# A change to a kernel

A Trainium2 kernel in raw Bass. Each change is traced through the code before it is run; then its result is given, and at the end why.

## The inputs

From the reference program:

~~~python
kernel_name = 'mk_sandwich_d4_jaxref_r8_ea86f2'
~~~

The reference program's inputs, by name, type and shape:

~~~text
L0_attn_x: float32 [8, 512, 128]
L0_attn_wq_w: float32 [128, 128]
L0_attn_wq_b: float32 [128]
L0_attn_wk_w: float32 [128, 128]
L0_attn_wk_b: float32 [128]
L0_attn_wv_w: float32 [128, 128]
L0_attn_wv_b: float32 [128]
L0_attn_wo_w: float32 [128, 128]
L0_attn_wo_b: float32 [128]
L0_attn_qn_w: float32 [8]
L0_attn_kn_w: float32 [8]
L0_ffn_w1_w: float32 [512, 128]
L0_ffn_w1_s: float32 [512]
L0_ffn_w2_w: float32 [512, 128]
L0_ffn_w2_s: float32 [512]
L0_ffn_h1_w: float32 [512, 512]
L0_ffn_h1_s: float32 [512]
L0_ffn_h2_w: float32 [512, 512]
L0_ffn_h2_s: float32 [512]
L0_ffn_w3_w: float32 [128, 512]
L0_ffn_w3_s: float32 [128]
L1_attn_W_qkv: float32 [384, 128]
L1_attn_b_qkv: float32 [384]
L1_ffn_norm_scale: float32 [128]
L1_ffn_gate_w: float32 [32, 128]
L1_ffn_gate_b: float32 [32]
L1_ffn_w1: float32 [32, 256, 128]
L1_ffn_b1: float32 [32, 256]
L1_ffn_w2: float32 [32, 128, 128]
L1_ffn_b2: float32 [32, 128]
L2_attn_norm_in_w: float32 [128]
L2_attn_conv_w: float32 [128, 1, 4]
L2_attn_conv_b: float32 [128]
L2_attn_q_w: float32 [128, 1024]
L2_attn_k_w: float32 [128, 1024]
L2_attn_v_w: float32 [128, 1024]
L2_attn_out_w: float32 [1024, 128]
L2_attn_alpha_w: float32 [128, 1024]
L2_attn_alpha_b: float32 [1024]
L2_attn_beta_w: float32 [128, 16]
L2_attn_beta_b: float32 [16]
L2_attn_head_norm_w: float32 [16, 64]
L2_attn_u1_w: float32 [128, 64]
L2_attn_u1_b: float32 [64]
L2_attn_u2_w: float32 [64, 128]
L2_attn_u2_b: float32 [128]
L2_attn_ff_norm_w: float32 [128]
L2_attn_ff_w1: float32 [128, 512]
L2_attn_ff_w3: float32 [128, 512]
L2_attn_ff_w2: float32 [512, 128]
L2_ffn_ln_w: float32 [128]
L2_ffn_Wg: float32 [128, 8]
L2_ffn_bg: float32 [8]
L2_ffn_W1a: float32 [8, 128, 512]
L2_ffn_b1a: float32 [8, 512]
L2_ffn_W1b: float32 [8, 128, 512]
L2_ffn_b1b: float32 [8, 512]
L2_ffn_W2: float32 [8, 512, 128]
L2_ffn_b2: float32 [8, 128]
L3_attn_Wq: float32 [128, 128]
L3_attn_bq: float32 [128]
L3_attn_Wdown: float32 [128, 32]
L3_attn_bdown: float32 [32]
L3_attn_Wup: float32 [32, 256]
L3_attn_bup: float32 [256]
L3_attn_Wout: float32 [128, 128]
L3_attn_bout: float32 [128]
L3_ffn_Wg: float32 [128, 8]
L3_ffn_gamma: float32 [8, 128]
L3_ffn_beta: float32 [8, 128]
L3_ffn_W1: float32 [8, 128, 512]
L3_ffn_b1: float32 [8, 512]
L3_ffn_W2: float32 [8, 512, 128]
L3_ffn_b2: float32 [8, 128]
~~~

## The kernel

This version passes the check below. Parts that the changes do not touch are left out, as marked.

~~~python
from contextlib import ExitStack
import numpy as np
import concourse.bass as bass
from concourse import mybir
F32 = mybir.dt.float32
I32 = mybir.dt.int32
ALU = mybir.AluOpType
ACT = mybir.ActivationFunctionType
AX = mybir.AxisListType
STAGES = (0, 1, 2, 3, 4, 5, 6, 7)
B, L, D = 8, 512, 128
P = 128
TB = L // P
# ... lines 14 to 22 left out
    def link(self, ins):
        ins.then_inc(self.sem, 1)
        self.n += 1
        self.eng.wait_ge(self.sem, self.n)
class Core:
    def __init__(self, nc, ctx, A):
        self.nc, self.A = nc, A
        sb = lambda n, s: ctx.enter_context(nc.sbuf_tensor(n, s, F32))
# ... lines 31 to 41 left out
        self.psum = ctx.enter_context(nc.psum_tensor("psum", [P, 8, L], F32))
        self.ps = [self.psum[:, i, :] for i in range(8)]
# ... lines 44 to 51 left out
class Stage:
# ... lines 53 to 56 left out
        core.stage_ctx, core.stage_tag, core.tokens = self.ctx, tag, {}
    def sb(self, name, shape, dt=F32):
        return self.ctx.enter_context(self.c.nc.sbuf_tensor(f"{self.tag}_{name}", shape, dt))
# ... lines 60 to 69 left out
def flat(ap):
    return ap.rearrange("p a b -> p (a b)")
class Norm:
    def __init__(self, st, name, eps, rms=False):
        self.st, self.eps, self.rms = st, eps, rms
# ... lines 75 to 109 left out
    def __init__(self, st, inner=None, eps=0.0, gamma=None, both=False, static=False):
        self.st, self.inner, self.gamma, self.both = st, inner, gamma, both
# ... lines 112 to 210 left out
        self.st = st
# ... lines 212 to 224 left out
def stage_ffn0(core):
    st = Stage(core, "f0")
# ... lines 227 to 235 left out
    ready = [s(f"bank{i}_ready") for i in range(4)]
    free = [s(f"bank{i}_free") for i in range(4)]
# ... lines 238 to 421 left out
        self.sb = [-(-((n * L * topk + E * (blk - 1)) // blk) // self.BPS) for n in batches]
# ... lines 423 to 434 left out
class Twice:
# ... lines 436 to 447 left out
    def pool_rstd(self, g, ch, b):
        at = slice(b * TB, (b + 1) * TB)
        g.wait_ge(self.var_ready, b + 1)
        g.tensor_scalar(self.var[:, at, 0], self.mv[:, at, 1], LN_EPS, None, ALU.add)
        ch.link(g.tensor_scalar(self.var[:, at, 1], self.mv[:, at, 1], 1.0 + self.eps, LN_EPS * self.eps, ALU.mult, ALU.add))
        g.tensor_tensor(self.rstd[:, at, :], self.var[:, at, :], self.c.mhalf[:, 0:2 * TB].rearrange("p (t a) -> p t a", a=2),
# ... lines 454 to 460 left out
def stage_routed(core, tag, inner, eps, residual, kind):
    st = Stage(core, tag)
# ... lines 463 to 468 left out
    tiles = [n * TB for n in pl.batches]
# ... lines 470 to 478 left out
    ones = st.sb("ones", [P, P])
# ... lines 480 to 512 left out
    T_, Y_, R_, C_ = 4, 5, 6, 7
# ... lines 514 to 522 left out
    def at(g, tick):
# ... lines 524 to 541 left out
    with nc.Block() as block:
# ... lines 543 to 614 left out
        def _(pe):
            turned_rows, turned, experts = [0], [0], [None]
            def turn(b, early=False):
# ... lines 618 to 622 left out
                bank = T_ + b % 2 if early else T_
                src = acc if relu else y2
                for t in range(TB):
                    r = pe.transpose(c.ps[bank][:, t * P:(t + 1) * P], src[:, b * TB + t, :], c.ident[:])
# ... lines 627 to 637 left out
            def ranks(g):
# ... lines 639 to 642 left out
                pe.matmul(c.ps[C_][:, 0:tiles[g] * E], ones[:], sel[:, 0:tiles[g], :].rearrange("p t e -> p (t e)"),
# ... lines 644 to 667 left out
            def up(u):
# ... lines 669 to 682 left out
                for i, done in ((0, a_ps), (1, b_ps)):
# ... lines 684 to 687 left out
                    r.then_inc(done, 1)
# ... lines 689 to 723 left out
            for u in range(NU):
                g = pl.group(u // FC)
                for j in range(pl.batches[g]):
                    b = pl.b0[g] + j
                    if u == at(g, 1 + 3 * j):
                        combine_t(b)
                    if u == at(g, 2 + 3 * j):
                        base(b)
                if g + 2 < G:
                    for j in range(pl.batches[g + 2]):
                        b = pl.b0[g + 2] + j
                        if u == at(g, 2 + 2 * j):
                            turn(b)
                        if u == at(g, 3 + 2 * j):
                            logits(b)
                    if u == at(g, last_logits(g) + 3):
# ... lines 740 to 745 left out
        def _(a):
            def turned(b, early=False):
# ... lines 748 to 750 left out
                bank = T_ + b % 2 if early else T_
                a.activation(xTs[:, b % 2, :], c.ps[bank], ACT.Identity, scale=1.0 if relu else gamma[:, 0:1]).then_inc(xT_ready, 1)
# ... lines 753 to 755 left out
            def combine_t(b):
# ... lines 757 to 759 left out
                a.activation(combT[:], c.ps[C_][0:E, :], ACT.Copy).then_inc(combT_ready, 1)
# ... lines 761 to 778 left out
            def front(u):
# ... lines 780 to 791 left out
                bank = 2 * (u % 2)
                if silu:
                    for j in range(BPS):
                        r = a.activation(ta[:, i, cols(j)], c.ps[bank][:, cols(j)], ACT.Silu,
# ... lines 796 to 799 left out
                for j in range(BPS):
                    a.activation(ta[:, i, cols(j)], c.ps[bank][:, cols(j)], ACT.Relu, bias=nb[:, k % WR, j, 0:1], scale=-1.0)
                a.wait_ge(b_ps, u + 1)
                for j in range(BPS):
                    a.activation(tb[:, i, cols(j)], c.ps[bank + 1][:, cols(j)], ACT.Relu, bias=nb[:, k % WR, j, 1:2], scale=-1.0)
                a.drain()
                a.activation(tc[:, i, :], ta[:, i, :], ACT.Sigmoid, scale=-1.702, bias=c1[:]).then_inc(ta_ready, 1)
            def evict(k):
# ... lines 808 to 810 left out
                a.activation(o[:, k % 2].rearrange("p t d -> p (t d)"), c.ps[Y_], ACT.Copy).then_inc(o_ready, 1)
# ... lines 812 to 827 left out
            for u in range(NU):
                g = pl.group(u // FC)
                for j in range(pl.batches[g]):
                    if u == at(g, 1 + 3 * j):
                        combine_t(pl.b0[g] + j)
                if g + 2 < G:
                    for j in range(pl.batches[g + 2]):
                        if u == at(g, 2 + 2 * j):
                            turned(pl.b0[g + 2] + j)
                    if u == at(g, last_logits(g) + 1):
# ... lines 838 to 851 left out
        def _(v):
# ... lines 853 to 888 left out
            def place(g):
# ... lines 890 to 895 left out
                ch.link(v.tensor_tensor_scan(inc2[:, 0:E * T], flat(first_of[T][:]), cnt2[:, 0:E * T], 0.0, ALU.mult, ALU.add))
# ... lines 897 to 899 left out
                ch.link(v.tensor_tensor_scan(flat(endb[:]), ones[:, 0:E], flat(nblk[:]), 0.0, ALU.mult, ALU.add))
# ... lines 901 to 989 left out
            v.memset(ones[:], 1.0)
# ... lines 991 to 1021 left out
            for u in range(NU):
                ch.reset()
                g = pl.group(u // FC)
                for j in range(pl.batches[g]):
                    if u == at(g, 3 + 3 * j):
                        base(pl.b0[g] + j)
                if g + 2 < G:
                    end = last_logits(g)
                    for j in range(pl.batches[g + 2]):
                        b = pl.b0[g + 2] + j
                        if u == at(g, 1 + 2 * j):
                            normed(b)
                    if u == at(g, end + 1):
                        route(g + 2)
                    if u == at(g, end + 2):
                        pick(g + 2)
                    if u == at(g, end + 3):
                        weigh(g + 2)
                    if u == at(g, end + 5):
                        place(g + 2)
                    if u == at(g, end + 6):
                        index(g + 2)
                    if u == at(g, end + 7):
# ... lines 1045 to 1067 left out
H, HD = 16, 8
WIN = 32
QB = 32
NB = L // QB
# ... lines 1072 to 1074 left out
def stage_attn0(core):
    st = Stage(core, "a0")
# ... lines 1077 to 1082 left out
    hm = st.load("headmask", [P, H // 2])
    wo, bo = st.load("wo", [P, D]), st.load("bo", [P, D])
    n1, post = Norm(st, "pre", LN_EPS), Post(st)
    NH, N, HP = 2 * H, B * TB, H // 2
    xn, xTp = st.sb("xn", [P, 2, TB, D]), st.sb("xTp", [P, 2, QB + L])
    raw, sq = st.sb("raw", [P, TB * NH, HD]), st.sb("sq", [P, TB * NH, HD])
# ... lines 1089 to 1102 left out
    def half(h):
        return slice(h * (P // 2), (h + 1) * (P // 2))
    with nc.Block() as block:
# ... lines 1106 to 1134 left out
        def _(pe):
# ... lines 1136 to 1158 left out
            def project_v(b, part):
# ... lines 1160 to 1165 left out
                for j in range(part * (NB // 2), (part + 1) * (NB // 2)):
                    for h in range(2):
                        r = pe.matmul(c.psum[half(h), TURN, (j % 8) * 64:(j % 8 + 1) * 64],
                                      xTp[:, b % 2, j * QB:j * QB + KW], wv[:, h, :], start=True, stop=True)
                r.then_inc(v_ps, 1)
            def scores(n):
# ... lines 1172 to 1175 left out
                for m in range(P // QB):
                    k = t * (P // QB) + m
                    for h in range(2):
                        r = pe.matmul(c.psum[m * QB:(m + 1) * QB, h, :], qT[half(h), b % 2, k * QB:(k + 1) * QB],
                                      kz[half(h), b % 2, :, k * QB:k * QB + KW], start=True, stop=True)
# ... lines 1181 to 1189 left out
            def values(n):
# ... lines 1191 to 1196 left out
                for i in range(HP):
                    for m in range(P // QB):
                        r = pe.matmul(c.psum[m * QB:(m + 1) * QB, OUT, i * PW:(i + 1) * PW],
# ... lines 1200 to 1256 left out
        def _(a):
            def copy_input(b):
                a.wait_ge(xT_ps, b + 1)
                a.activation(xTp[:, b % 2, QB:], c.ps[TURN], ACT.Copy).then_inc(xT_ready, 1)
            def squares(b):
                a.wait_ge(raw_ready, b + 1)
                a.activation(sq[:], raw[:], ACT.Square).then_inc(sq_ready, 1)
# ... lines 1264 to 1266 left out
            def queries(b):
                a.wait_ge(q_turned, b + 1)
                a.activation(qT[:, b % 2, :], c.ps[2], ACT.Copy, scale=nw[:, 0:1])
            def keys(b, heads):
                a.wait_ge(k_turned, b + 1)
                for h in heads:
                    r = a.activation(kz[:, b % 2, h, QB:], c.ps[3], ACT.Copy, scale=hm[:, h:h + 1])
                if h + 1 == HP:
                    r.then_inc(kz_ready, 1)
            def values(b, part):
                a.wait_ge(v_ps, 2 * b + part + 1)
                at = slice(part * (NB // 2), (part + 1) * (NB // 2))
                for h in range(2):
                    r = a.activation(vz[half(h), b % 2, at, :, h * (HD + 1):h * (HD + 1) + HD],
                                     c.psum[half(h), TURN, :].rearrange("p (j i d) -> p j i d", i=HP, d=HD), ACT.Copy)
# ... lines 1282 to 1285 left out
            def probs_turned(n):
                a.wait_ge(pt_ps, n + 1)
                a.activation(pT[:, n % 2].rearrange("p i q -> p (i q)"), c.psum[:, PT:PT + 2, :].rearrange("p a n -> p (a n)"),
                             ACT.Copy).then_inc(pt_ready, 1)
            def copy_output(b):
                a.wait_ge(oT_ps, b + 1)
                a.activation(oT[:], c.ps[TURN][:], ACT.Copy).then_inc(oT_ready, 1)
# ... lines 1293 to 1331 left out
        def _(v):
# ... lines 1333 to 1338 left out
            def unscaled(b):
                v.wait_ge(qk_ps, b + 1)
                ch.link(v.tensor_tensor(raw[:].rearrange("p (t h) d -> p t (h d)", t=TB),
                                        c.psum[:, QK:QK + 2, :].rearrange("p a (t n) -> p (a t) n", t=2),
# ... lines 1343 to 1346 left out
            def mean_squares(b):
                v.wait_ge(sq_ready, b + 1)
                ch.link(v.tensor_reduce(rstd[:, :, 0], sq[:], AX.X, ALU.add))
# ... lines 1350 to 1357 left out
            def masked(n):
                t = n % TB
                v.wait_ge(s_ready, n + 1)
                ch.link(v.tensor_tensor(pr[:, t, :, :], c.psum[:, SCORES:SCORES + 2, :].rearrange("p a (h k) -> p (a h) k", k=KW),
# ... lines 1362 to 1379 left out
            for i in range(2):
                for h in range(2):
                    v.memset(vz[half(h), i, :, :, h * (HD + 1) + HD:(h + 1) * (HD + 1)], 1.0)
            ch.link(v.tensor_scalar(hm[:], hm[:], nw[:, 1:2], None, ALU.mult))
# ... lines 1384 to 1433 left out
def stage_attn1(core):
    st = Stage(core, "a1")
# ... lines 1436 to 1453 left out
    with nc.Block() as block:
# ... lines 1455 to 1547 left out
        def _(a):
            def copy_input(b):
                a.wait_ge(xT_ps, b + 1)
                a.activation(xT[:, b % 2, :], c.ps[7][:], ACT.Copy).then_inc(xT_ready, 1)
# ... lines 1552 to 1567 left out
            for b in range(B):
# ... lines 1569 to 1571 left out
                a.activation(prT[:, 1, :], c.ps[5][:], ACT.Copy).then_inc(pt3_ready, 1)
# ... lines 1573 to 1644 left out
def stage_attn3(core):
    st = Stage(core, "a3")
# ... lines 1647 to 1688 left out
    with nc.Block() as block:
# ... lines 1690 to 1817 left out
        def _(a):
# ... lines 1819 to 1827 left out
            def copy_input(b):
                a.wait_ge(x_ps, b + 1)
                a.activation(xT[:], c.ps[3][:], ACT.Copy).then_inc(xT_ready, 1)
# ... lines 1831 to 1836 left out
            def copy_sums(b):
                a.wait_ge(o_ps, b + 1)
                a.activation(oT[:], c.ps[5][:], ACT.Copy).then_inc(oT_ready, 1)
# ... lines 1840 to 1870 left out
        def _(v):
# ... lines 1872 to 1881 left out
            def rotate(b):
# ... lines 1883 to 1887 left out
                kv = c.psum[:, 1:3, :].rearrange("p a (t n) -> p (a t) n", t=2)
# ... lines 1889 to 1892 left out
                half = HD // 2
# ... lines 1894 to 1897 left out
                v.tensor_tensor(x2[:, :, :, 0:half], x[:, :, :, half:HD],
                                sin[:, :, 0:half].unsqueeze(2).broadcast_to((P, TB, 2 * H, half)), ALU.mult)
                ch.link(v.tensor_tensor(x2[:, :, :, half:HD], x[:, :, :, 0:half],
                                        sin[:, :, half:HD].unsqueeze(2).broadcast_to((P, TB, 2 * H, half)), ALU.mult))
# ... lines 1902 to 1975 left out
DH, NPAIR = 64, 8
CH = 64
NC = L // CH
LEVELS = 6
# ... lines 1980 to 1984 left out
def stage_delta_in(core):
    st = Stage(core, "d")
# ... lines 1987 to 1997 left out
    cv_ready, hs_ready = [s(f"conv{i}_ready") for i in range(2)], [s(f"hs{i}_ready") for i in range(2)]
# ... lines 1999 to 2002 left out
    with nc.Block() as block:
# ... lines 2004 to 2017 left out
        def _(pe):
# ... lines 2019 to 2026 left out
            def betas(b):
# ... lines 2028 to 2033 left out
                for u in range(NC):
                    for h in range(2):
                        r = pe.matmul(c.psum[h * DH:(h + 1) * DH, 6 + i, u * NPAIR:(u + 1) * NPAIR],
                                      c.xT[:, b * L + u * CH:b * L + (u + 1) * CH], bw[:, h * NPAIR:(h + 1) * NPAIR],
# ... lines 2038 to 2114 left out
                    second(b + 2)
                if b >= 1:
                    betas(b - 1)
            betas(B - 1)
            v.drain().then_inc(b_ready, 1)
    st.ctx.close()
def stage_delta(core):
    st = Stage(core, "e")
    c, nc, s = core, core.nc, core.sem
    load = st.load
    HC = CH // 2
    low = load("low", [P, LEVELS, HC])
    lowi = st.sb("lowi", [P, LEVELS, HC], I32)
    eye = load("eye", [P, CH])
# ... lines 2129 to 2135 stand in the diff
    al, be, tail, tailn = st.sb("al", [P, L]), st.sb("be", [P, L]), st.sb("tail", [P, L]), st.sb("tailn", [P, L])
    k, kd, kdH, tH = st.sb("k", [P, L]), st.sb("kd", [P, 2, L]), st.sb("kdH", [P, 2, L]), st.sb("tH", [P, TB])
    N = st.sb("N", [P, LEVELS - 1, L])
    T, TT0, TT, TTH = (st.sb(n, [P, L]) for n in ("T", "TT0", "TT", "TTH"))
    Z, ZX, TX, NA = st.sb("Z", [P, NC, HC]), st.sb("ZX", [P, TB, CH]), st.sb("TX", [P, TB, CH]), st.sb("NA", [P, TB, CH])
    AT, ATX = st.sb("AT", [P, L]), st.sb("ATX", [P, TB, 4, CH])
    ket, bvn, bv = st.sb("ket", [P, NC, DH]), st.sb("bvn", [P, NC, DH]), st.sb("bv", [P, NC, DH])
    owp = st.sb("owp", [P, D])
    S, U = st.sb("S", [P, DH]), st.sb("U", [P, 2, DH])
    y, ysq = st.sb("y", [P, L]), st.sb("ysq", [P, L])
    ssb, rk = st.sb("ssb", [P, 2, TB, 2]), st.sb("rk", [P, TB, 2])
    rq = [st.sb(f"rq{n}", [P, 2 * TB]) for n in range(3)]
    su = st.sb("su", [P, TB, 2])
    w_ready, w_free, hs_ready, hs_free = s("w_ready"), s("w_free"), s("hs_ready"), s("hs_free")
    qk_ps, sq_ready, ss_ps, ss_ready, root_ready = s("qk_ps"), s("sq_ready"), s("ss_ps"), s("ss_ready"), s("root_ready")
# ... lines 2151 to 2157 stand in the diff
    t_ps, t_copied, t_ready, tt_ready = s("T_ps"), s("T_copied"), s("T_ready"), s("TT_ready")
    l5_act, gx_fwd, nx_ready = s("kd5_to_act"), s("cross_seen"), s("cross_ready")
    zx_ps, zx_ready, tx_ps, tx_ready = s("ZX_ps"), s("ZX_ready"), s("TX_ps"), s("TX_ready")
    ks_done, ke_ps, ket_ready, kdh_done = s("ks_done"), s("ke_ps"), s("ket_ready"), s("kdH_done")
    u_ps, u_ready, s_ps, s_ready, p_ps, r_ready = s("U_ps"), s("U_ready"), s("S_ps"), s("S_ready"), s("P_ps"), s("R_ready")
    o_ps, y_ready, sy_ps, su_ready, rs_ready = s("O_ps"), s("y_ready"), s("ysum_ps"), s("ysum_ready"), s("scale_ready")
    out_ps, out_free, consts_ready, t0_ready = s("out_ps"), s("out_free"), s("consts_ready"), s("T0_ready")
    Z_, T_, G_, H_, O_, Q_, K_, X_ = range(8)
    LAST = B * NPAIR
    UNROLL = 13
    def half(h):
        return slice(h * DH, (h + 1) * DH)
    def chunk(u):
        return slice(u * CH, (u + 1) * CH)
    def block(t):
        return slice(t * P, (t + 1) * P)
    def odd(ap, m):
        return ap.rearrange("p (b c) -> p b c", c=2 * m)[:, :, m:2 * m]
    def even(ap, m):
        return ap.rearrange("p (b c) -> p b c", c=2 * m)[:, :, 0:m]
    def tails(l, of=tail):
        if l == 0:
            return al[:]
        at = L - (L >> (l - 1))
        return of[:, at:at + (L >> l)]
    def both_odd(ap, m):
        return ap.rearrange("p n (b c) -> p n b c", c=2 * m)[:, :, :, m:2 * m]
    def both_even(ap, m):
        return ap.rearrange("p n (b c) -> p n b c", c=2 * m)[:, :, :, 0:m]
    chunks = lambda ap: ap.rearrange("p (u n) -> p u n", u=NC)
    eyes = eye[:].unsqueeze(1).broadcast_to((P, NC, CH))
    with nc.Block() as block_:
        @block_.sync
        def _(sp):
            st.issue_loads(sp)
            sp.dma_start(W[:], c.A["e_w"][0:P, :]).then_inc(w_ready, 16)
            with sp.Fori(0, LAST + 1) as i:
                sp.wait_ge(w_free, 1)
                sp.sem_clear(w_free)
                sp.dma_start(W[:], c.A["e_w"][bass.ds((((i + 1) % LAST) // B) * P, P), :]).then_inc(w_ready, 16)
# ... lines 2198 to 2200 left out
        def _(g):
            ch = Chain(g, core.lasting_sem("pool_chain"))
            ch.reset()
            def carry_k(l, src):
                m, nb = 1 << l, L >> (l + 1)
                gate = tails(l).rearrange("p (b o) -> p b o", o=2)[:, :, 1:2].broadcast_to((P, nb, m))
                return g.tensor_tensor(even(k[:], m), even(src[:], m), gate, ALU.mult)
            def carry_kq(l, dst, src):
                m, nb = 1 << l, L >> (l + 1)
                gate = tails(l).rearrange("p (b o) -> p b o", o=2)[:, :, 0:1]
                return g.tensor_tensor(both_odd(dst[:], m), both_odd(src[:], m),
                                       gate.unsqueeze(1).broadcast_to((P, 2, nb, m)), ALU.mult)
            def tail_products():
                for l in range(LEVELS + 1):
                    pairs = tails(l, tailn).rearrange("p (b o) -> p b o", o=2)
                    ch.link(g.tensor_tensor(tails(l + 1, tailn), pairs[:, :, 0], pairs[:, :, 1], ALU.mult))
            def hidden(i):
                g.tensor_copy(hs[:], c.xT[:, bass.ds((i % B) * L, L)]).then_inc(hs_ready, 1)
            def roots():
                g.wait_ge(ss_ready, 1)
                g.sem_clear(ss_ready)
                flat_ss = ssb[:].rearrange("p n t h -> p (n t h)")
                g.tensor_tensor(flat_ss, flat_ss, half_power[:], ALU.pow).then_inc(root_ready, 1)
            def gated_queries():
                g.wait_ge(al_ready, 1)
                g.sem_clear(al_ready)
                return g.tensor_tensor(kdn[:, 1, :], kqn[:, 1, :], al[:], ALU.mult)
            def gated_keys():
                g.wait_ge(kq_ready, 1)
                g.sem_clear(kq_ready)
                return g.tensor_tensor(kdn[:, 0, :], kqn[:, 0, :], al[:], ALU.mult)
            def carry(l):
# ... lines 2233 to 2235 left out
                r = carry_kq(l, kd, kd)
                if l + 1 == LEVELS:
                    r.then_inc(l5_act, 1)
                carry_k(l, k).then_inc(lv_ready, 1)
            g.memset(half_power[:], 0.5)
            for t in (AT, T, TTH, k, tailn):
                g.memset(t[:], 0.0)
            for t in (NA, ket, bv, ATX, kdH):
                g.memset(t[:], 0.0)
            g.memset(tH[:], 0.0)
            ch.link(g.memset(N[:], 0.0))
            g.sem_inc(kdh_done, 1)
            g.sem_inc(rs_ready, 1)
            hidden(0)
            roots()
            gated_queries()
            ch.link(gated_keys())
            g.sem_inc(kd_ready, 1)
            g.sem_inc(kd_free, 1)
# ... lines 2255 to 2264 stand in the diff
                g.wait_ge(hs_free, 1)
                g.sem_clear(hs_free)
                hidden(i + 1)
                g.tensor_copy(owp[:], ow[:, bass.ds(((i + LAST - 1) % LAST) // B, 1), :].rearrange("p o d -> p (o d)"))
                carry(2)
                carry(3)
                roots()
                carry(4)
                gated_queries()
                tail_products()
                carry(5)
                gated_keys().then_inc(kd_ready, 1)
                g.wait_ge(su_ready, 1)
                g.sem_clear(su_ready)
                flat_su = su[:].rearrange("p t h -> p (t h)")
                g.tensor_tensor(flat_su, flat_su, c.mhalf[:, 0:2 * TB], ALU.pow).then_inc(rs_ready, 1)
                g.wait_ge(gr_ps, 1)
                g.sem_clear(gr_ps)
# ... lines 2283 to 2289 stand in the diff
        def _(pe):
            st.wait_loads(pe)
            pe.wait_ge(consts_ready, 1)
            pe.sem_clear(consts_ready)
            def diagonal():
                pe.wait_ge(ket_ready, 1)
                pe.sem_clear(ket_ready)
                for u in range(NC):
                    for h in range(2):
                        r = pe.matmul(c.psum[half(h), X_, chunk(u)], kn[half(h), chunk(u)], kqn[half(h), 1, chunk(u)],
                                      start=True, stop=True)
                r.then_inc(d_ps, 1)
            def gram_chunk(l, keys, gated, u):
                for h in range(2):
                    r = pe.matmul(c.psum[half(h), G_, chunk(u)], keys[half(h), chunk(u)],
                                  both_odd(gated[half(h), :, chunk(u)], 1 << l), start=True, stop=True)
                return r
            def gram(l, keys, gated, free, done):
# ... lines 2308 to 2311 left out
                r.then_inc(done, 1)
            def cross_block(t):
                for h in range(2):
                    r = pe.matmul(c.psum[half(h), G_, block(t)], k[half(h), chunk(2 * t)], kd[half(h), :, chunk(2 * t + 1)],
                                  start=True, stop=True)
                return r
            def z_and_gram(l):
# ... lines 2319 to 2322 left out
                pe.wait_ge(lv_ready, 1)
                pe.sem_clear(lv_ready)
                pe.wait_ge(gr_free, 1)
                pe.sem_clear(gr_free)
                for u in range(NC):
                    for h in range(2):
                        r = pe.matmul(c.psum[half(1 - h), Z_, u * HC:(u + 1) * HC], N[half(h), l - 1, chunk(u)],
                                      even(T[half(h), chunk(u)], 1 << l), start=True, stop=True)
                        if u + 1 == NC:
                            r.then_inc(z_ps[h], 1)
                    if l + 1 < LEVELS:
                        r = gram_chunk(l + 1, k, kd, u)
# ... lines 2335 to 2337 left out
            def t_step(l):
# ... lines 2339 to 2345 left out
                for u in range(NC):
                    for h in range(2):
                        r = pe.matmul(even(c.psum[half(h), T_, chunk(u)], 1 << l), left[half(h), chunk(u)], Z[half(h), u, :],
                                      start=False, stop=False, skip_group_check=True)
                r.then_inc(t_ps, 1)
            def cross_z():
                pe.wait_ge(t_ready, 1)
                pe.sem_clear(t_ready)
                for t in range(TB):
                    for h in range(2):
                        r = pe.matmul(c.psum[half(h), Z_, chunk(t)], NA[half(h), t, :], T[half(h), chunk(2 * t)], start=True, stop=True)
                r.then_inc(zx_ps, 1)
            def cross_t():
# ... lines 2359 to 2362 left out
                for t in range(TB):
                    for h in range(2):
                        r = pe.matmul(c.psum[half(h), Z_, chunk(TB + t)], ZX[half(h), t, :], TTH[half(h), chunk(2 * t + 1)],
                                      start=True, stop=True)
                r.then_inc(tx_ps, 1)
            def solve(t):
# ... lines 2369 to 2374 left out
                for h in range(2):
                    pe.matmul(c.psum[half(h), H_, P:P + DH], TTH[half(h), chunk(2 * t)], bv[half(h), 2 * t, :], start=True, stop=True)
                for h in range(2):
                    pe.matmul(c.psum[half(h), H_, P + DH:2 * P], TX[half(h), t, :], bv[half(h), 2 * t, :], start=True, stop=False)
                for h in range(2):
                    r = pe.matmul(c.psum[half(h), H_, P + DH:2 * P], TTH[half(h), chunk(2 * t + 1)], bv[half(h), 2 * t + 1, :],
                                  start=False, stop=True)
                r.then_inc(u_ps, 1)
            def state_and_output(t):
                pe.wait_ge(u_ready, 1)
                pe.sem_clear(u_ready)
                if t + 1 < TB:
                    for n in range(2):
                        for h in range(2):
                            r = pe.matmul(c.psum[half(h), H_, 2 * P:2 * P + DH], ket[half(h), 2 * t + n, :], U[half(h), n, :],
                                          start=(n == 0), stop=(n == 1))
                    r.then_inc(s_ps, 1)
                for h in range(2):
                    pe.matmul(c.psum[half(h), O_, block(t)], U[half(h), 0, :], ATX[half(h), t, 0:2, :],
                              start=(t == 0), stop=False, skip_group_check=True)
                for h in range(2):
                    r = pe.matmul(c.psum[half(h), O_, chunk(2 * t + 1)], U[half(h), 1, :], ATX[half(h), t, 2, :],
# ... lines 2397 to 2399 left out
            def from_state(t):
# ... lines 2401 to 2405 left out
                for n in range(2):
                    for h in range(2):
                        r = pe.matmul(c.psum[half(h), H_, chunk(n)], kdH[half(h), 0, chunk(2 * t + n)], S[half(h), :],
                                      start=True, stop=True)
                r.then_inc(p_ps, 1)
                for h in range(2):
                    pe.matmul(c.psum[half(h), O_, block(t)], S[half(h), :], kdH[half(h), 1, block(t)],
                              start=True, stop=False, skip_group_check=True)
            def project_qk():
                pe.wait_ge(w_ready, 16)
                pe.sem_clear(w_ready)
                pe.wait_ge(hs_ready, 1)
                pe.sem_clear(hs_ready)
                for n in range(2):
                    r = pe.matmul(c.ps[Q_ + n][:], W[:, n * P:(n + 1) * P], hs[:], start=True, stop=True)
                r.then_inc(qk_ps, 1)
            def square_sums():
                pe.wait_ge(sq_ready, 1)
                pe.sem_clear(sq_ready)
# ... lines 2425 to 2432 stand in the diff
                r.then_inc(ab_ps, 1)
            def key_norms():
                pe.wait_ge(rk_ready, 1)
                pe.sem_clear(rk_ready)
                for h in range(2):
                    r = pe.matmul(c.psum[half(h), X_, :], ones[:], sq[:, h, :], start=True, stop=True)
                r.then_inc(rk_ps, 1)
            def project_v():
                for u in range(NC):
                    for h in range(2):
                        r = pe.matmul(c.psum[half(h), Q_, chunk(u)], hs[:, chunk(u)], W[:, 4 * P + h * DH:4 * P + (h + 1) * DH],
                                      start=True, stop=True)
                r.then_inc(v_ps, 1)
            def head_sums():
                pe.wait_ge(kq_pe, 1)
                pe.sem_clear(kq_pe)
# ... lines 2449 to 2456 stand in the diff
                for t in range(TB):
                    for h in range(2):
                        r = pe.matmul(c.ps[Q_ + h][:, block(t)], y[half(h), block(t)],
                                      owp[half(h), :], start=True, stop=True)
                r.then_inc(out_ps, 1)
            def keys_by_tokens():
                pe.wait_ge(ks_done, 1)
                pe.sem_clear(ks_done)
                for u in range(NC):
                    for h in range(2):
                        r = pe.matmul(c.psum[half(h), X_, chunk(u)], k[half(h), chunk(u)], eye[half(h), :], start=True, stop=True)
                r.then_inc(ke_ps, 1)
            project_qk()
            square_sums()
            project_gates()
            key_norms()
            pe.wait_ge(kq_pe, 1)
            pe.sem_clear(kq_pe)
            pe.matmul(c.ps[T_][:], W[:, 0:P], hs[:], start=True, stop=True)
            project_v()
# ... lines 2477 to 2489 stand in the diff
                pe.sem_clear(lv_ready)
                gram(1, k, kd, gr_free, gr_ps)
                solve(0)
                state_and_output(0)
                from_state(1)
                z_and_gram(1)
                solve(1)
                t_step(1)
                pe.wait_ge(out_free, 1)
                pe.sem_clear(out_free)
                project_qk()
                state_and_output(1)
                from_state(2)
# ... lines 2503 to 2511 stand in the diff
                solve(3)
                z_and_gram(4)
                key_norms()
                state_and_output(3)
                project_v()
                t_step(4)
                head_sums()
                z_and_gram(5)
                output()
                t_step(5)
                keys_by_tokens()
            with pe.Fori(0, (LAST + 1) // UNROLL):
                for _ in range(UNROLL):
                    step()
            for token in (nx_ready, t_ready, tt_ready, ket_ready, kdh_done, kd_ready):
                pe.wait_ge(token, 1)
                pe.sem_clear(token)
        @block_.scalar
        def _(a):
# ... lines 2531 to 2537 stand in the diff
                a.sem_clear(qk_ps)
                a.activation(sq[:], c.psum[:, Q_:Q_ + 2, :], ACT.Square)
            def raw_qk():
                a.activation(kqn[:, 1, :], c.ps[Q_][:], ACT.Copy)
                a.activation(kn[:], c.ps[K_][:], ACT.Copy).then_inc(sq_ready, 1)
            def gate_alpha():
                a.wait_ge(ab_ps, 1)
                a.sem_clear(ab_ps)
                a.activation(al[:], c.ps[Q_][:], ACT.Sigmoid, bias=W[:, 5 * P:5 * P + 1]).then_inc(al_ready, 1)
            def gate_beta():
                a.activation(be[:], c.ps[K_][:], ACT.Sigmoid, bias=W[:, 5 * P + 1:5 * P + 2]).then_inc(be_ready, 1)
            def t_copy(l):
                token = t_ps if l else t0_ready
                a.wait_ge(token, 1)
                a.sem_clear(token)
                if l == 0:
                    a.activation(T[:], c.ps[T_][:], ACT.Copy).then_inc(t_ready, 1)
                else:
                    a.activation(even(T[:], 1 << l), even(c.ps[T_][:], 1 << l), ACT.Copy).then_inc(t_ready, 1)
                    a.drain().then_inc(t_copied, 1)
            def z_copy():
                a.wait_ge(z_ps[0], 1)
                a.sem_clear(z_ps[0])
                a.activation(flat(Z[half(0)]), c.psum[half(1), Z_, 0:NC * HC], ACT.Copy).then_inc(z_ready[0], 1)
            def u_copy():
                a.wait_ge(u_ps, 1)
                a.sem_clear(u_ps)
                a.activation(flat(U), c.ps[H_][:, P:2 * P], ACT.Copy).then_inc(u_ready, 1)
            squares()
            raw_qk()
            gate_alpha()
# ... lines 2569 to 2581 stand in the diff
                t_copy(1)
                u_copy()
                squares()
                a.wait_ge(kn_free, 1)
                a.sem_clear(kn_free)
                raw_qk()
                z_copy()
                t_copy(2)
                u_copy()
                gate_alpha()
                z_copy()
                t_copy(3)
                gate_beta()
                u_copy()
                z_copy()
                a.activation(flat(bv), flat(bvn), ACT.Copy).then_inc(bv_moved, 1)
                a.wait_ge(o_ps, 1)
                a.sem_clear(o_ps)
                a.activation(y[:], c.ps[O_][:], ACT.Copy)
                a.activation(ysq[:], c.ps[O_][:], ACT.Square).then_inc(y_ready, 1)
# ... lines 2602 to 2608 stand in the diff
                cross = c.ps[G_].rearrange("p (t n j) -> p t n j", n=2, j=CH)
                a.activation(NA[:], cross[:, :, 0, :], ACT.Copy)
                a.activation(ATX[:, :, 1, :], cross[:, :, 1, :], ACT.Copy).then_inc(nx_ready, 1)
# ... lines 2612 to 2622 stand in the diff
            ch.reset()
# ... lines 2624 to 2632 stand in the diff
            v.tensor_tensor(ow[:], ow[:], hnw[:].unsqueeze(2).broadcast_to((P, NPAIR, D)), ALU.mult)
            ch.link(v.tensor_copy(chunks(TT0[:]), eyes))
            v.sem_inc(consts_ready, 1)
            v.sem_inc(tt_ready, 1)
            def masked(l, seen):
                m = 1 << l
                nb = HC // m
                v.wait_ge(seen, 1)
                v.sem_clear(seen)
                gr = c.ps[G_].rearrange("p (u n b c) -> p u n b c", n=2, u=NC, c=m)
                wide = lambda ap: ap.rearrange("p (b c) -> p b c", c=m).unsqueeze(1).broadcast_to((P, NC, nb, m))
                cols = lambda ap: ap.rearrange("p (u b c) -> p u b c", u=NC, c=2 * m)[:, :, :, m:2 * m]
                if l == 0:
                    ch.link(v.copy_predicated(cols(TT0[:]), wide(lowi[:, 0, :]), gr[:, :, 0]))
# ... lines 2647 to 2650 left out
            def z_copy():
                v.wait_ge(z_ps[1], 1)
                v.sem_clear(z_ps[1])
                v.tensor_copy(flat(Z[half(1)]), c.psum[half(0), Z_, 0:NC * HC]).then_inc(z_ready[1], 1)
            def transposed(l):
                v.wait_ge(t_copied, 1)
                v.sem_clear(t_copied)
                if l < LEVELS - 1:
                    v.transpose((TTH if l == LEVELS - 2 else TT)[:], T[:]).then_inc(tt_ready, 1)
                    return
                for h in range(2):
                    lo = h * DH
                    r = v.transpose(chunks(TTH[lo:lo + HC, :])[:, :, HC:], chunks(T[lo + HC:lo + DH, :])[:, :, 0:HC])
                r.then_inc(tt_ready, 1)
            def state(t):
                v.wait_ge(s_ps, 1)
                v.sem_clear(s_ps)
                new = c.ps[H_][:, 2 * P:2 * P + DH]
                r = v.scalar_tensor_tensor(S[:], S[:], tH[:, t:t + 1], new, ALU.mult, ALU.add) if t else v.tensor_copy(S[:], new)
                r.then_inc(s_ready, 1)
            def residual(t):
                v.wait_ge(p_ps, 1)
                v.sem_clear(p_ps)
                own = flat(bv)[:, block(t)]
                v.tensor_tensor(own, own, c.ps[H_][:, 0:P], ALU.add).then_inc(r_ready, 1)
            def accumulate(i, h, ts):
                for t in ts:
                    acc = c.xn[:, bass.ds(((i + B - 2) % B) * TB + t, 1), :].rearrange("p o d -> p (o d)")
# ... lines 2679 to 2685 stand in the diff
                v.wait_ge(root_ready, 1)
                v.sem_clear(root_ready)
                ch.link(v.tensor_scalar(ssb[:], ssb[:], DELTA_EPS, None, ALU.add))
                nq = ssb[:, 0].rearrange("p t h -> p (t h)")
                v.scalar_tensor_tensor(rq[2][:], nq, DELTA_EPS, nq, ALU.mult, ALU.mult)
                ch.link(v.reciprocal(rk[:], ssb[:, 1]))
            def key_scales(h):
                return v.tensor_tensor(sq[:, h, :].rearrange("p (t n) -> p t n", t=TB),
                                       c.ident[:].unsqueeze(1).broadcast_to((P, TB, P)),
                                       rk[:, :, h:h + 1].broadcast_to((P, TB, P)), ALU.mult)
            def normed_keys():
                v.wait_ge(rk_ps, 1)
                v.sem_clear(rk_ps)
                ch.link(v.tensor_tensor(kn[:], kn[:], c.ps[X_][:], ALU.mult))
                v.wait_ge(be_ready, 1)
                v.sem_clear(be_ready)
                ch.link(v.scalar_tensor_tensor(kqn[:, 0, :], kn[:], -1.0, be[:], ALU.mult, ALU.mult))
                v.sem_inc(kq_pe, 1)
                v.sem_inc(kq_ready, 1)
            def values(i):
# ... lines 2706 to 2711 left out
                beta = flat(c.beta[:, :, :, :].rearrange("p a t h -> p a (t h)"))[
                    :, bass.ds(((i % LAST) // B) * B * NC + (i % B) * NC, NC)]
                v.tensor_tensor(bvn[:], c.ps[Q_].rearrange("p (u d) -> p u d", d=DH),
                                beta.unsqueeze(2).broadcast_to((P, NC, DH)), ALU.mult).then_inc(bv_read, 1)
# ... lines 2716 to 2721 left out
            with v.Fori(0, LAST + 1) as i:
# ... lines 2723 to 2729 left out
                v.tensor_copy(flat(TX), c.ps[Z_][:, TB * CH:]).then_inc(tx_ready, 1)
# ... lines 2731 to 2734 left out
                ch.link(v.tensor_copy(rq[0][:], rq[1][:]))
                ch.link(v.tensor_copy(rq[1][:], rq[2][:]))
# ... lines 2737 to 2747 left out
                ch.link(v.copy_predicated(chunks(AT[:]), eyei[:].unsqueeze(1).broadcast_to((P, NC, CH)), chunks(c.ps[X_])))
# ... lines 2749 to 2751 left out
                z_copy()
                masked(3, gr_fwd)()
                residual(2)
                sums_in()
                transposed(2)
                z_copy()
                norms()
                state(2)
                masked(4, gr_fwd)()
                residual(3)
                key_scales(0)
                key_scales(1).then_inc(rk_ready, 1)
                z_copy()
                transposed(3)
# ... lines 2766 to 2772 stand in the diff
                transposed(4)
                z_copy()
                transposed(5)
            v.wait_ge(at_free, 1)
            v.sem_clear(at_free)
            v.wait_ge(rs_ready, 1)
            v.sem_clear(rs_ready)
            v.wait_ge(out_ps, 1)
            v.sem_clear(out_ps)
            ch.link(accumulate(LAST + 1, 0, range(TB)))
            ch.link(accumulate(LAST + 1, 1, range(TB)))
    st.ctx.close()
FF = 512
def stage_delta_out(core):
    st = Stage(core, "g")
    c, nc, s = core, core.nc, core.sem
# ... lines 2789 to 2806 left out
    with nc.Block() as block:
# ... lines 2808 to 2920 left out
        def _(a):
            st.wait_loads(a)
            def copy_input(b):
# ... lines 2924 to 2926 left out
                a.activation(xTs[:, i, :], c.ps[i][:], ACT.Copy).then_inc(x_ready[i], 1)
# ... lines 2928 to 2933 left out
            def copy_sums(b):
# ... lines 2935 to 2937 left out
                a.activation(y2T[:, i, :], c.ps[6 + i][:], ACT.Copy, scale=gamma[:]).then_inc(y2T_ready[i], 1)
# ... lines 2939 to 3035 left out
        core = Core(nc, ctx, A)
# ... lines 3037 to 3063 left out
def layout(I):
# ... lines 3065 to 3085 left out
    A.update(d_gamma=columns(f("norm_in_w")), d_cw=f("conv_w").reshape(D, KCONV), d_cb=columns(f("conv_b")),
             d_betaw=f("beta_w").reshape(D, NPAIR, 2).transpose(0, 2, 1).reshape(D, 2 * NPAIR),
             d_betab=np.repeat(f("beta_b").reshape(NPAIR, 2).T, DH, axis=0))
    pair = lambda w: w.reshape(w.shape[0], NPAIR, P).transpose(1, 0, 2)
    each = lambda w: np.repeat(w.reshape(-1, 2 * NPAIR), DH, axis=1)
# ... lines 3091 to 3093 left out
    slot = np.arange(CH // 2)
    masks = []
    for m in (1 << l for l in range(LEVELS)):
        col = slot // m * 2 * m + m + slot % m
        masks.append(np.arange(P)[:, None] % CH // m == col[None, :] // m - 1)
    A.update(e_hnw=columns(f("head_norm_w").reshape(-1)), e_low=np.stack(masks, 1).astype(np.float32), e_ow=f("out_w").reshape(NPAIR, P, D).transpose(1, 0, 2),
             e_eye=np.tile(np.eye(CH, dtype=np.float32), (2, 1)))
# ... lines 3101 to 3110 left out
    tiles = lambda a: a.astype(np.float32).reshape(TB, P, HD).transpose(1, 0, 2)
# ... lines 3112 to 3142 left out
~~~

## The check

Each version is built for the chip and then run in the instruction-level simulator with its race detector on. The run must end, and the outputs must be finite and agree with the reference within bounds. A version can fail by a data race, a semaphore race, a deadlock, NaN or inf, wrong values, a read of memory that it has not written, or a refusal by the build. The simulator fills memory that was never written with NaN and refuses most reads of bytes that still belong to an earlier tile.

## Change 1, to the kernel above

~~~diff
--- before.py
+++ after.py
@@ -2129,7 +2129,7 @@
     eyei = st.sb("eyei", [P, CH], I32)
     ow = load("ow", [P, NPAIR, D])
     hnw = load("hnw", [P, NPAIR])
-    ones, hm = st.sb("ones", [P, DH]), st.sb("headmask", [P, 2])
+    ones = st.sb("ones", [P, DH])
     half_power = st.sb("half_power", [P, 16])
     W, hs = st.sb("w", [P, WCOLS]), st.sb("hs", [P, L])
     sq, kn, kqn, kdn = st.sb("sq", [P, 2, L]), st.sb("kn", [P, L]), st.sb("kqn", [P, 2, L]), st.sb("kdn", [P, 2, L])
@@ -2151,7 +2151,7 @@
     rk_ready, rk_ps, ab_ps, al_ready, be_ready = s("rk_ready"), s("rk_ps"), s("ab_ps"), s("alpha_ready"), s("beta_ready")
     kq_ready, kq_pe, kd_ready = s("kq_ready"), s("kq_to_pe"), s("kd_ready")
     v_ps, bv_read, bv_moved = s("v_ps"), s("v_read"), s("bv_moved")
-    k_free, kd_free, even_ready, kn_free = s("k_free"), s("kd_free"), s("even_ready"), s("kn_free")
+    k_free, kd_free, even_ready, kn_free, kd_read = s("k_free"), s("kd_free"), s("even_ready"), s("kn_free"), s("kd_read")
     d_ps, at_free, gr0_ps, gr_ps, gr_fwd, gr_free = s("diag_ps"), s("AT_free"), s("gram0_ps"), s("gram_ps"), s("gram_seen"), s("gram_free")
     n_ready, lv_ready = s("N_ready"), s("scaled_ready")
     z_ps, z_ready = [s(f"Z{h}_ps") for h in range(2)], [s(f"Z{h}_ready") for h in range(2)]
@@ -2255,10 +2255,12 @@
             tail_products()
             with g.Fori(0, LAST + 1) as i:
                 ch.reset()
+                g.wait_ge(kd_read, 1)
+                g.sem_clear(kd_read)
+                carry_kq(0, kd, kdn)
                 g.wait_ge(k_free, 1)
                 g.sem_clear(k_free)
-                carry_k(0, kn)
-                carry_kq(0, kd, kdn).then_inc(lv_ready, 1)
+                carry_k(0, kn).then_inc(lv_ready, 1)
                 ch.link(g.tensor_copy(tail[:], tailn[:]))
                 carry(1)
                 g.sem_inc(kn_free, 1)
@@ -2283,7 +2285,10 @@
                 g.sem_inc(gx_fwd, 1)
                 carry_k(LEVELS, k).then_inc(ks_done, 1)
                 carry_kq(LEVELS, kdH, kd).then_inc(kdh_done, 1)
-                g.tensor_copy(tH[:], tails(LEVELS + 1)).then_inc(kd_free, 1)
+                ch.link(g.tensor_copy(tH[:], tails(LEVELS + 1)))
+                g.sem_inc(kd_free, 1)
+            g.wait_ge(kd_read, 1)
+            g.sem_clear(kd_read)
             g.wait_ge(hs_free, 1)
             g.sem_clear(hs_free)
         @block_.tensor
@@ -2425,8 +2430,12 @@
                 for n in range(2):
                     for t in range(TB):
                         at = 2 * (n * TB + t)
-                        r = pe.matmul(c.ps[X_][:, at:at + 2], sq[:, n, block(t)], hm[:], start=True, stop=True)
-                r.then_inc(ss_ps, 1)
+                        for a in range(2):
+                            for h in range(2):
+                                r = pe.matmul(c.psum[half(a), X_, at + h:at + h + 1], sq[half(h), n, chunk(2 * t + a)],
+                                              ones[half(h), 0:1], start=True, stop=True)
+                                if n + 1 == 2 and t + 1 == TB:
+                                    r.then_inc(ss_ps, 1)
             def project_gates():
                 for n in range(2):
                     r = pe.matmul(c.ps[Q_ + n][:], W[:, (2 + n) * P:(3 + n) * P], hs[:], start=True, stop=True)
@@ -2449,8 +2458,12 @@
                 pe.wait_ge(y_ready, 1)
                 pe.sem_clear(y_ready)
                 for t in range(TB):
-                    r = pe.matmul(c.ps[X_][:, 2 * t:2 * t + 2], ysq[:, block(t)], hm[:], start=True, stop=True)
-                r.then_inc(sy_ps, 1)
+                    for a in range(2):
+                        for h in range(2):
+                            r = pe.matmul(c.psum[half(a), X_, 2 * t + h:2 * t + h + 1], ysq[half(h), chunk(2 * t + a)],
+                                          ones[half(h), 0:1], start=True, stop=True)
+                            if t + 1 == TB:
+                                r.then_inc(sy_ps, 1)
             def output():
                 pe.wait_ge(bv_read, 1)
                 pe.sem_clear(bv_read)
@@ -2477,13 +2490,14 @@
             pe.wait_ge(bv_read, 1)
             pe.sem_clear(bv_read)
             pe.sem_inc(out_ps, 1)
+            pe.sem_inc(ke_ps, 1)
             def step():
                 pe.wait_ge(kd_ready, 1)
                 pe.sem_clear(kd_ready)
                 gram(0, kn, kdn, nx_ready, gr0_ps)
                 cross_z()
+                diagonal()
                 cross_t()
-                diagonal()
                 pe.wait_ge(even_ready, 1)
                 pe.sem_clear(even_ready)
                 pe.wait_ge(lv_ready, 1)
@@ -2503,9 +2517,9 @@
                 z_and_gram(2)
                 square_sums()
                 t_step(2)
+                project_gates()
                 solve(2)
                 z_and_gram(3)
-                project_gates()
                 state_and_output(2)
                 from_state(3)
                 t_step(3)
@@ -2531,7 +2545,7 @@
             st.wait_loads(a)
             a.sem_inc(nx_ready, 1)
             a.sem_inc(t_ready, 1)
-            a.sem_inc(ket_ready, 1)
+            a.sem_inc(kd_read, 1)
             a.sem_inc(at_free, 1)
             def squares():
                 a.wait_ge(qk_ps, 1)
@@ -2569,13 +2583,16 @@
             gate_beta()
             a.sem_inc(bv_moved, 1)
             with a.Fori(0, LAST + 1) as i:
+                a.wait_ge(ke_ps, 1)
+                a.sem_clear(ke_ps)
+                a.activation(odd(k[:], 1), odd(kn[:], 1), ACT.Copy).then_inc(k_free, 1)
+                a.activation(flat(ket), c.ps[X_][:], ACT.Copy).then_inc(ket_ready, 1)
                 a.wait_ge(kd_free, 1)
                 a.sem_clear(kd_free)
-                a.activation(odd(k[:], 1), odd(kn[:], 1), ACT.Copy).then_inc(k_free, 1)
+                a.activation(both_even(kd[:], 1), both_even(kdn[:], 1), ACT.Copy).then_inc(even_ready, 1)
                 a.wait_ge(zx_ps, 1)
                 a.sem_clear(zx_ps)
                 a.activation(flat(ZX), c.ps[Z_][:, 0:TB * CH], ACT.Copy).then_inc(zx_ready, 1)
-                a.activation(both_even(kd[:], 1), both_even(kdn[:], 1), ACT.Copy).then_inc(even_ready, 1)
                 u_copy()
                 t_copy(0)
                 z_copy()
@@ -2602,7 +2619,7 @@
                 t_copy(4)
                 a.wait_ge(l5_act, 1)
                 a.sem_clear(l5_act)
-                a.activation(both_even(kdH[:], CH), both_even(kd[:], CH), ACT.Copy)
+                a.activation(both_even(kdH[:], CH), both_even(kd[:], CH), ACT.Copy).then_inc(kd_read, 1)
                 z_copy()
                 a.wait_ge(gx_fwd, 1)
                 a.sem_clear(gx_fwd)
@@ -2612,11 +2629,11 @@
                 a.activation(ATX[:].rearrange("p t (a b) j -> p t a b j", b=2)[:, :, :, 0, :],
                              AT[:].rearrange("p (t a j) -> p t a j", a=2, j=CH), ACT.Copy).then_inc(at_free, 1)
                 t_copy(5)
-                a.wait_ge(ke_ps, 1)
-                a.sem_clear(ke_ps)
-                a.activation(flat(ket), c.ps[X_][:], ACT.Copy).then_inc(ket_ready, 1)
+            a.wait_ge(ke_ps, 1)
+            a.sem_clear(ke_ps)
             a.wait_ge(kd_free, 1)
             a.sem_clear(kd_free)
+            a.sem_inc(ket_ready, 1)
         @block_.vector
         def _(v):
             ch = Chain(v, core.lasting_sem("dve_chain"))
@@ -2624,9 +2641,6 @@
             v.memset(ones[:], 1.0)
             v.memset(su[:], 0.0)
             v.memset(rq[1][:], 1.0)
-            ch.link(v.memset(hm[:], 0.0))
-            for h in range(2):
-                v.memset(hm[half(h), h:h + 1], 1.0)
             st.wait_loads(v)
             v.tensor_copy(lowi[:], low[:])
             v.tensor_copy(eyei[:], eye[:])
@@ -2679,7 +2693,7 @@
                     r = v.scalar_tensor_tensor(acc, c.ps[Q_ + h][:, block(t)], su[:, t, h:h + 1], acc, ALU.mult, ALU.add)
                 return r
             def sums_in():
-                v.wait_ge(ss_ps, 1)
+                v.wait_ge(ss_ps, 4)
                 v.sem_clear(ss_ps)
                 v.tensor_copy(ssb[:].rearrange("p n t h -> p (n t h)"), c.ps[X_][:, 0:4 * TB]).then_inc(ss_ready, 1)
             def norms():
@@ -2766,7 +2780,7 @@
                 normed_keys()
                 masked(5, gr_fwd)()
                 values(i + 1)
-                v.wait_ge(sy_ps, 1)
+                v.wait_ge(sy_ps, 4)
                 v.sem_clear(sy_ps)
                 v.scalar_tensor_tensor(su[:].rearrange("p t h -> p (t h)"), c.ps[X_][:, 0:2 * TB], 1.0 / DH, rq[0][:],
                                        ALU.mult, ALU.add).then_inc(su_ready, 1)
~~~

### Trace

1. The hunks, in order.
- `hm` is dropped; semaphore `kd_read` is added.
- GpSimd loop head: waits `kd_read`, runs `carry_kq(0, kd, kdn)`, then waits `k_free`; `lv_ready` now rides on `carry_k(0, kn)` alone.
- GpSimd loop tail: the `tH` copy is chained before `kd_free`; a final `kd_read` wait follows the loop.
- `square_sums`: each `hm` matmul becomes four 64×64 matmuls with one output column in bank `X_`; `ss_ps` rises four times.
- `head_sums`: the same for `ysq` and `sy_ps`.
- TensorE primes `ke_ps`; `diagonal()` moves ahead of `cross_t()`; `project_gates()` moves ahead of `solve(2)`.
- ScalarE primes `kd_read` in place of `ket_ready`; the `ket` copy moves from the loop's end to its head behind `ke_ps`; the even `kd` copy moves behind `kd_free`; the `kdH` copy raises `kd_read`; the epilogue waits `ke_ps` and raises `ket_ready`.
- VectorE: the `hm` memsets go; the waits on `ss_ps` and `sy_ps` become 4.

2. Token counts. `LAST` = 64, so 65 trips; TensorE runs 5 × 13 = 65 steps.
- `ke_ps`: 1 primed + 65; waits 65 + 1.
- `ket_ready`: 65 + 1 from the epilogue; `diagonal` waits 65 times, the token loop once.
- `kd_read`: 1 + 65; waits 65 + 1.
- `kd_free`: 1 + 65; waits 65 + 1. `k_free`: 65 and 65.
- `ss_ps`: with n = 1, t = 3 the a, h loops give 4 increments; `sy_ps` with t = 3 gives 4. Both match the new waits, and the clear follows the fourth.

The counts balance.

3. Values of the sums. Old: out[token of block t, h] = sum over the partitions of half h. New: `sq[half(h), n, chunk(2 * t + a)]` against `ones[half(h), 0:1]` lands on partitions `half(a)`, column `at + h`. Block t is chunks 2t and 2t+1, so the same 16 columns get the same sums. `start=True` clears only bits, and nothing accumulates here. `v.memset(ones[:], 1.0)` precedes `consts_ready`, which TensorE waits on. In the printed lines of this stage `hm` has no user left.

4. Row tiles in one bank. For fixed a, h = 0 reads partitions 0-63 and h = 1 reads 64-127: two row tiles. Both write `c.psum[half(a), X_, ...]`, the same bank and the same quadrants, columns `at` and `at + 1`. No wait stands between them: the loop body holds only the matmul and an optional `then_inc`. Do they collide? The Trainium skill, page "PSUM — Partial Sum Buffer", states that different row tiles may not use one bank at the same time, that software has to synchronise them, and that such writes into one bank and quadrant were measured to give silently wrong sums at one or two columns. Matmuls of distinct row groups run concurrently, so program order does not separate them. First case: prologue `square_sums()`, n = 0, t = 0, a = 0: column 0 from rows 0-63, column 1 from rows 64-127, both on partitions 0-63 of bank 7. In `diagonal` the two row tiles go to different halves; in the Z matmuls `half(1 - h)` also keeps them apart; `output` uses `Q_ + h`. The new loops have no such separation. This is a bank conflict on every schedule, 16 pairs per call, in the first `square_sums()` of the stage.

5. First `ket` copy. Trip 0: `a.wait_ge(ke_ps, 1)` is met by `pe.sem_inc(ke_ps, 1)`, which follows `pe.wait_ge(bv_read, 1)`. The copy reads all of bank `X_`. Is it written? Prologue `key_norms()` writes `c.psum[half(h), X_, :]` for both halves. Is that write complete, and VectorE's read of `X_` done? `normed_keys` waits `rk_ps`, links its read of `c.ps[X_]`, then raises `kq_pe`, which TensorE waits on before the priming. That also orders the `kn` write before `odd(kn[:], 1)` is read. The content is finite; before the change trip 0 used the memset zeros in `ket`, and the result belongs to a dummy trip. The GpSimd memset of `ket` precedes `hidden(0)` and a chained `N` memset, hence `hs_ready`, hence everything on TensorE.

6. `ket` and `X_` in later trips. Trip i copy waits for `keys_by_tokens` of step i−1; matmuls complete in order, so the `ket` reads of `state_and_output(2)` are done. `diagonal` overwrites `X_` only after `ket_ready`. The copy into `odd(k[:], 1)` now waits `ke_ps` in place of `kd_free`: `ke_ps` follows `ks_done` from `carry_k(LEVELS, k)` and `cross_block`'s reads on TensorE, so every earlier access to `k` is covered.

7. `kd`. `carry_kq(0, kd, kdn)` of trip i+1 writes odd columns. ScalarE's read of `both_even(kd[:], CH)` is ordered by `kd_read`. TensorE's `cross_block` reads precede `gr_ps`, which GpSimd waits on. GpSimd's own `carry_kq(LEVELS, kdH, kd)` precedes the chained `tH` copy. `gated_keys()` writes `kdn` earlier on the same engine and partitions, with that chain between. ScalarE's even write waits `kd_free`, raised after the chain.

8. `lv_ready` on `carry_k` only. `gram(1, k, kd, ...)` reads `kd` after `lv_ready`. The `kd` write is the earlier GpSimd instruction; each core works through its partitions in FIFO order, and the later instruction completes only when all eight cores have finished. `carry(l)` has this shape with `carry_kq` first. The suspicion closes on per-core order.

9. Clears. Can `kd_read` rise twice before a clear? ScalarE's increment in trip i follows `l5_act` of GpSimd trip i, which follows that trip's clear. `ke_ps` of step i follows `diagonal`, which waits `ket_ready`, raised after ScalarE's clear. The epilogue `a.sem_inc(ket_ready, 1)` follows the last `ke_ps`, thus TensorE's clear in step 64.

10. Cycles. ScalarE trip i: `ke_ps`, `ket_ready`, `kd_free`, `even_ready`, `zx_ps`. TensorE: `gram(0)`, `cross_z`, `diagonal` (needs `ket_ready`, raised without any need of step i), `cross_t`. GpSimd's `kd_free` of trip i−1 needs `gr_ps` of step i−1 and nothing of step i. No cycle appears in the printed lines. The waits inside `diagonal`'s neighbour `cross_t` are left out.

11. `project_gates()` earlier. It overwrites `Q_` and `K_`. ScalarE's reads in `squares` and `raw_qk` end with `sq_ready`, which `square_sums` waits on just before. ScalarE meets `gate_alpha` after the second `u_copy`, before `solve(2)` is needed. `al` is overwritten after `kn_free`, which ScalarE waits on earlier and GpSimd raises after the chained `tail` copy, behind both level-0 carries. `gated_keys` of the previous trip lies earlier still.

12. Weighing. Counts, clears and the reordered accesses close on printed lines. What stays open is step 4: consecutive matmuls from different row tiles into one bank and quadrant with no semaphore between them, met in the prologue of `stage_delta` and in every trip. The increments placed on each of the last four matmuls order them against VectorE, not against one another. The forecast is a failure by PSUM bank conflict, with some chance that single-column writes get through the check.

Verdict before the run: it fails with a data race (chance of passing: 36 in 100).

### Result

The version failed with a data race.

~~~text
PsumBankConflict: PSUM bank conflict (core 0): PE WRITE(psum) and the earlier PE WRITE(psum) both use PSUM bank 7, partitions 0-31, and nothing orders them: the earlier instruction is PE instruction #3936 and engine PE is only synchronized with PE instructions through #3935. PSUM collision: two Tensor Engine matmuls from different row tiles (stationary operands at SBUF partitions 0 and 64, tiling mode 64x64) write the same PSUM bank quadrant (partitions 0-63 and 0-63) without ordering. The PE array runs different row tiles of one tiling mode concurrently; on trn2 this is NRT error 1004 (PSUM_COLLISION) at 4 or more fp32 columns per matmul and silently wrong sums at 1-2 columns.
Prior Instruction I-18720 :  PE Matmult out=[dt.float32@psum_set+3584:[[4096, 64], [1, 1]]] in=[dt.float32@e_ones_set:[[64, 64], [1, 1]], dt.float32@e_sq_set:[[1024, 64], [1, 64]]] start_tensor_calc=True stop_tensor_calc=True tile_size=(64, 64) tile_position=(0, 0) 
Current Instruction I-18721 :  PE Matmult out=[dt.float32@psum_set+3585:[[4096, 64], [1, 1]]] in=[dt.float32@e_ones_set+4096:[[64, 64], [1, 1]], dt.float32@e_sq_set+65536:[[1024, 64], [1, 64]]] start_tensor_calc=True stop_tensor_calc=True tile_size=(64, 64) tile_position=(64, 0) 
Prior Instruction Traceback:
  File 
~~~

## Trying a fix

Step 4 found this: I-18720 and I-18721 are its first pair, row tiles 0 and 64 writing columns 0 and 1 of bank 7, partitions 0-63. A repair must put a completion wait between different row tiles on each half; `head_sums` has the same slip.

~~~diff
--- before.py
+++ after.py
@@ -2428,13 +2428,16 @@
                 pe.wait_ge(sq_ready, 1)
                 pe.sem_clear(sq_ready)
-                for n in range(2):
-                    for t in range(TB):
-                        at = 2 * (n * TB + t)
-                        for a in range(2):
+                for cross in range(2):
+                    for n in range(2):
+                        for t in range(TB):
+                            at = 2 * (n * TB + t)
                             for h in range(2):
+                                a = h ^ cross
                                 r = pe.matmul(c.psum[half(a), X_, at + h:at + h + 1], sq[half(h), n, chunk(2 * t + a)],
                                               ones[half(h), 0:1], start=True, stop=True)
                                 if n + 1 == 2 and t + 1 == TB:
                                     r.then_inc(ss_ps, 1)
+                    if cross == 0:
+                        pe.wait_ge(ss_ps, 2)
             def project_gates():
                 for n in range(2):
@@ -2458,11 +2461,14 @@
                 pe.wait_ge(y_ready, 1)
                 pe.sem_clear(y_ready)
-                for t in range(TB):
-                    for a in range(2):
+                for cross in range(2):
+                    for t in range(TB):
                         for h in range(2):
+                            a = h ^ cross
                             r = pe.matmul(c.psum[half(a), X_, 2 * t + h:2 * t + h + 1], ysq[half(h), chunk(2 * t + a)],
                                           ones[half(h), 0:1], start=True, stop=True)
                             if t + 1 == TB:
                                 r.then_inc(sy_ps, 1)
+                    if cross == 0:
+                        pe.wait_ge(sy_ps, 2)
             def output():
                 pe.wait_ge(bv_read, 1)
~~~

Within a pass, row tiles 0 and 64 write different halves of bank 7. The wait for 2 completes the first pass before the tiles swap halves. Each call still gives four increments, and VectorE clears only after the fourth, hence after TensorE's wait. The new risk is a second waiter on `ss_ps` and `sy_ps`; a further fault in the reordered accesses may also have been hidden. A pass is likelier than not. Chance of passing: 79 in 100.

The patched version passed the check.

The run confirms that one completion wait per call, with the matmuls regrouped into two passes, closes the conflict in `square_sums` and `head_sums`, and that a second waiter on `ss_ps` and `sy_ps` is accepted; the patched version was not run on a chip. The patch cures the fault and keeps the 64-row split without `hm`. The "must" above is too strong: giving the two row tiles different banks would also keep them apart, without a wait. No run tested the `head_sums` hunk or the reordering hunks alone.

## Why change 1 failed

The rule comes from the message and from the Trainium skill, page "PSUM — Partial Sum Buffer", which agree: two different row tiles of one tiling mode must not write one bank and quadrant unordered, whatever their columns. Before the change each matmul here spanned all 128 rows through `hm`, so it was one row tile and had no partner to collide with.

On a chip the results would be at risk: that page reports silently wrong sums at one or two columns (this kernel on a chip: not run).

The trace in hindsight. The trace's forecast was right, and step 4 decided it. Its 16 pairs hold for `square_sums` (2 × 4 × 2); `head_sums` has 8.

Step 11 is false in "ScalarE meets `gate_alpha` after the second `u_copy`": it is the third `u_copy` of the trip. That copy waits for the `u_ps` of `solve(2)`, so "before `solve(2)` is needed" is false as well; `ab_ps` is raised earlier, so no cycle follows.

Steps 5, 7 and 10 rested partly on left-out lines (where `normed_keys` is called, the bodies of `gram`, `z_and_gram`, `cross_t`); step 5's "dummy trip" was a guess.

Step 12's doubt is settled: single-column writes are caught. The patched version keeps the `kd_read`, `ke_ps` and reordering hunks, which clears them together, and in the simulator only.

To carry over. When a matmul is split by rows into row tiles, list for each output bank and 32-partition quadrant which row tiles write it; two different row tiles there, with no completion wait between them, can collide even on disjoint columns.
